# A change to a kernel

A Trainium2 kernel in raw Bass. Each change is traced through the code before it is run; then its result is given, and at the end why.

## The inputs

From the reference program:

~~~python
kernel_name = 'mk_macaron_d2_jaxref_r8_595ff7'
~~~

The reference program's inputs, by name, type and shape:

~~~text
L0_attn_x: float32 [4, 1024, 128]
L0_attn_Wq: float32 [128, 128]
L0_attn_Wk: float32 [128, 128]
L0_attn_Wv: float32 [128, 128]
L0_attn_Wo: float32 [128, 128]
L0_attn_norm_w: float32 [128]
L0_ffn_Wg: float32 [128, 8]
L0_ffn_W1: float32 [8, 128, 256]
L0_ffn_W2: float32 [8, 256, 128]
L1_attn_key_in: float32 [256, 4, 128]
L1_attn_value_in: float32 [256, 4, 128]
L1_attn_ln_g: float32 [128]
L1_attn_ln_b: float32 [128]
L1_attn_Wu: float32 [256, 128]
L1_attn_bu: float32 [256]
L1_attn_Wv: float32 [256, 128]
L1_attn_bv: float32 [256]
L1_attn_Wb: float32 [128, 128]
L1_attn_bb: float32 [128]
L1_attn_qqw: float32 [128]
L1_attn_qqb: float32 [128]
L1_attn_qkw: float32 [128]
L1_attn_qkb: float32 [128]
L1_attn_lqw: float32 [128]
L1_attn_lqb: float32 [128]
L1_attn_lkw: float32 [128]
L1_attn_lkb: float32 [128]
L1_attn_Wo: float32 [128, 256]
L1_attn_bo: float32 [128]
L1_attn_w_rel: float32 [127]
L1_ffn_Wr: float32 [8, 128]
L1_ffn_W1: float32 [8, 128, 512]
L1_ffn_b1: float32 [8, 512]
L1_ffn_W2: float32 [8, 512, 128]
L1_ffn_b2: float32 [8, 128]
~~~

## The kernel

This version passes the check below. Parts that the changes do not touch are left out, as marked.

~~~python
from contextlib import ExitStack
import concourse.bass as bass
from concourse import mybir
F32 = mybir.dt.float32
BF16 = mybir.dt.bfloat16
F16 = mybir.dt.float16
I32 = mybir.dt.int32
ALU = mybir.AluOpType
ACT = mybir.ActivationFunctionType
AX = mybir.AxisListType.X
ds = bass.ds
P = 128
E = 8
NMAX = 512
# ... lines 15 to 22 left out
def program(nc, d, out):
    B, L, D = d["x"].shape
    T = B * L
    NT = T // P
    NS = T // NMAX
    TPS = NMAX // P
# ... lines 29 to 35 left out
    with ctx:
        def sb(name, shape, dt=F32):
            return ctx.enter_context(nc.sbuf_tensor(name, shape, dt))
        def sem(name):
            return ctx.enter_context(nc.semaphore(name))
        def sems(stage, *names):
            return {n: sem(f"{stage}_{n}") for n in names}
# ... lines 43 to 56 left out
        bank = [ctx.enter_context(nc.psum_tensor(f"bank{i}", [P, NMAX], F32)) for i in range(8)]
# ... lines 58 to 63 left out
        arena = sb("arena", [P, 11520])
# ... lines 65 to 127 left out
        PART = NT // 2
# ... lines 129 to 146 left out
        ld = sems("load", "ident", "wr", "consts", "w0", "w2", "w1", "w1b", "consts2", "gla", "gau", "rows")
        pr = sems("prep", "pool", "wsum", "wc", "w0h", "w0l", "w1h", "w1l", "gla", "gau", "gau_mm", "rows")
# ... lines 149 to 153 left out
        def load_sync(sp):
# ... lines 155 to 170 left out
            for t, n in ((wqT, "wqT"), (wkT, "wkT"), (wvT, "wvT"), (woT, "woT"), (normw, "norm_w")):
                sp.dma_start(t[:], d[n]).then_inc(ld["gla"], 16)
# ... lines 173 to 188 left out
        def first_high(act):
            def cast(i):
                if i in (4, 5):
                    act.wait_ge(ld["w0"], LD_W0)
                    o = slice(E // 2 * (i - 4), E // 2 * (i - 3))
                    nc.scalar.activation(w1h0[:, o], st_w1_0[:, o], ACT.Copy).then_inc(pr["w0h"], 1)
                if i in (6, 7):
                    act.wait_ge(ld["w2"], 16 * E)
                    o = slice(E // 2 * (i - 6), E // 2 * (i - 5))
                    nc.scalar.activation(w2h0[:, o], st_w2_0[:, o], ACT.Copy).then_inc(pr["w0h"], 1)
            return cast
        def split_high(act):
            for st, hi, lo, (q, v) in splits:
                act.wait_ge(ld[q], v)
                for i in range(PIECES):
                    o = slice(SPLIT * i, SPLIT * (i + 1))
                    nc.scalar.activation(hi[:, o], st[:, o], ACT.Copy).then_inc(pr["w1h"], 1)
        def split_low(dve, which):
            st, hi, lo, loads = splits[which]
            for i in range(PIECES):
                o = slice(SPLIT * i, SPLIT * (i + 1))
                dve.wait_ge(pr["w1h"], PIECES * which + i + 1)
                nc.vector.tensor_tensor(lo[:, o], st[:, o], hi[:, o], ALU.subtract).then_inc(pr["w1l"], 1)
        def rows_pool(pool):
# ... lines 213 to 236 left out
            for q, part in ((0, a), (32, b), (64, f)):
                done(nc.gpsimd.tensor_copy(brows[q:q + E], part[q:q + E]))
# ... lines 239 to 250 left out
        def layernorm(src, dst, groups, raw=None, halves=False):
            by_pool = NS // 2 * (halves == "rows")
            s = layer_sems("ln", dict(stat=NT, chain=len(groups) * MOMENTS[1], scal=len(groups), norm=NT, turned=NS,
# ... lines 254 to 257 left out
            s.update(src=src, dst=dst, groups=[(a, b) for a, b in zip(at, at[1:])], raw=raw, halves=halves)
# ... lines 259 to 262 left out
        def moments_by_steps(dve, s, g):
            a, b = s["groups"][g]
            q, n = s.at("chain", g * MOMENTS[1])
# ... lines 266 to 311 left out
        def some_steps(chain):
            for _ in range(4):
                next(chain, None)
        def finish_steps(chain):
            for _ in chain:
                pass
        def norm0_vector(dve, s):
            chain = iter(())
            group = 0
            for b in range(B):
                dve.wait_ge(loaded[b], 16)
                for t in range(GROUP * b, GROUP * (b + 1)):
                    ln_stats(s, [t])
                    for _ in range(3):
                        next(chain, None)
# ... lines 327 to 331 left out
                if GROUP * (b + 1) == s["groups"][group][1]:
                    finish_steps(chain)
                    chain = moments_by_steps(dve, s, group)
                    group += 1
            finish_steps(chain)
# ... lines 337 to 340 left out
        def ln_halves(dve, s, blocks):
            for i in blocks:
                o = slice(NMAX * i, NMAX * (i + 1))
# ... lines 344 to 347 left out
        def ln_rows_pool(pool, s):
            for i in range(NS // 2, NS):
                tiles = slice(TPS * i, TPS * (i + 1))
# ... lines 351 to 353 left out
        def ln_rows(dve, s, blocks):
            for i in blocks:
                tiles = slice(TPS * i, TPS * (i + 1))
# ... lines 357 to 360 left out
        def ln_tensor(pe, s, after, early=None):
# ... lines 362 to 384 left out
        def ln_scalar(act, s, after=None, behind=None, early=None):
# ... lines 386 to 392 left out
            def evict(i):
                o = slice(NMAX * i, NMAX * (i + 1))
# ... lines 395 to 404 left out
            def rows(i):
                norms(i)
                if s["rows"]:
                    tiles = slice(TPS * i, TPS * (i + 1))
# ... lines 409 to 445 left out
        def over_e(a):
            return a.unsqueeze(2).to_broadcast([P, NT, E])
        def over_t(a):
            return a.unsqueeze(1).to_broadcast([P, NT, E])
# ... lines 450 to 479 left out
        def moe(stage, ln, index, FC, w1, w2, wr, bias, top2, order, lg=None):
# ... lines 481 to 489 left out
            s.update(ln=ln, FC=FC, w1=w1, w2=w2, wr=wr, bias=bias, top2=top2, index=index, order=order, K=K, tiles=n)
# ... lines 491 to 620 left out
        def moe_scalar(act, s, meanwhile=None, late=()):
            FC = s["FC"]
# ... lines 623 to 634 left out
            def plain(t, k):
                waits(t)
                for i in range(FC // 2):
                    o = slice(NMAX * i, NMAX * (i + 1))
# ... lines 639 to 641 left out
            def biased(t, k, e):
                waits(t)
                for u in range(FC):
                    o = slice(W * u, W * u + W)
# ... lines 646 to 662 left out
        WITHIN, TOTAL = NMAX - 2 * E, NMAX - E
# ... lines 664 to 673 left out
        def moe_vector(dve, s, early=None, late=None):
            FC, chain, K, tiles = s["FC"], s["route"], s["K"], s["tiles"]
            n = 0
            def done(ins):
                nonlocal n
                n += 1
                ins.then_inc(chain, 1)
                dve.wait_ge(chain, n)
# ... lines 682 to 689 left out
            def scaled():
# ... lines 691 to 707 left out
            else:
                i32 = lambda a: a.bitcast(I32)
                shifted()
                scaled()
                dve.wait_ge(*s.at("exp", 1))
                done(nc.vector.tensor_reduce(small[:, 1, :], v3(R_A), AX, ALU.add))
                done(nc.vector.reciprocal(small[:, 2, :], small[:, 1, :]))
# ... lines 715 to 726 left out
                for i in range(SEARCH):
# ... lines 728 to 730 left out
                    last.then_inc(chain, 1)
                    mark["counts"].append(n + 1)
                    nc.vector.tensor_tensor(i32(grid), i32(cand).unsqueeze(1).to_broadcast([P, 4, 4]),
                                            i32(bits[i % 2]).unsqueeze(2).to_broadcast([P, 4, 4]), ALU.bitwise_or)\
                        .then_inc(chain, 1)
                    nc.vector.tensor_scalar(i32(bits[1 - i % 2]), i32(bits[i % 2]), 2, None, ALU.logical_shift_right).then_inc(chain, 1)
                    n += 3
                    dve.wait_ge(chain, n)
                    dve.wait_ge(*s.at("count", i + 1))
                    done(nc.vector.scalar_tensor_tensor(kept, bank[7][:, 256:260].unsqueeze(1).to_broadcast([P, 4, 4]),
# ... lines 741 to 749 left out
                done(nc.vector.tensor_copy(thr_in[:], goal[0:E].unsqueeze(2).to_broadcast([E, 2, P])))
# ... lines 751 to 757 left out
                done(nc.vector.tensor_tensor(rt[:, R_W, :].rearrange("p (e t) -> p e t", e=E), eqb.rearrange("p (e t) -> p e t", e=E),
                                             bank[7][:, 260 + E:260 + 2 * E].unsqueeze(2).to_broadcast([P, E, NT]), ALU.mult))
# ... lines 760 to 773 left out
            A = ALIGN[K]
# ... lines 775 to 780 left out
            done(nc.vector.tensor_tensor(rt[:, R_C, :].rearrange("p (e t) -> p e t", e=E), inc.rearrange("p (e t) -> p e t", e=E),
                                         base.unsqueeze(2).to_broadcast([P, E, NT]), ALU.add))
# ... lines 783 to 793 left out
            for q in range(2 * K):
                k, part = q // 2, slice(PART * (q % 2), PART * (q % 2) + PART)
                if q >= 2:
                    dve.wait_ge(*s.at("inv", q - 1))
                lo, hi = (a[:, k, part].unsqueeze(1) for a in (slot_lo, slot_hi))
                nc.vector.tensor_tensor(lo_hot[q % 2], iota, lo.to_broadcast([P, P, PART]), ALU.is_equal)
                done(nc.vector.tensor_tensor(hi_hot[:, 0:tiles], iota[:, 0:tiles], hi.to_broadcast([P, tiles, PART]),
                                             ALU.is_equal))
                done(nc.vector.tensor_tensor(hi_tok[q % 2][:, 0:tiles], hi_hot[:, 0:tiles],
                                             token_no[:, part].unsqueeze(1).to_broadcast([P, tiles, PART]), ALU.mult))
                nc.vector.memset(srch[:, 23:24], 0.0).then_inc(s["onehot"], 1)
            pairs = s["pairs"]
            done(nc.vector.tensor_tensor(tcmp, starts[:, 2 if K == 1 else 0].unsqueeze(2).to_broadcast([1, UNITS, E]),
                                         end[0:1].unsqueeze(1).to_broadcast([1, UNITS, E]), ALU.is_ge))
# ... lines 808 to 813 left out
            if K == 2:
                scaled()
# ... lines 816 to 821 left out
            else:
# ... lines 823 to 825 left out
                done(nc.vector.reciprocal(small[:, 5, :], small[:, 0, :]))
# ... lines 827 to 847 left out
            def finish(t):
# ... lines 849 to 852 left out
                if s["bias"]:
# ... lines 854 to 856 left out
                    nc.vector.tensor_tensor(ysb[:, k % YRING], y, b2_all[:, ds(e, P)].unsqueeze(1).to_broadcast([P, 2, P]), ALU.add)\
# ... lines 858 to 877 left out
        def combine(dve, s, quad, next_stats, chain=iter(())):
            K, tiles = s["K"], s["order"][QUAD * quad:QUAD * (quad + 1)]
            gates = [small[:, 3, :], small[:, 4, :]]
            for k in range(K):
                for i, t in enumerate(tiles):
# ... lines 883 to 888 left out
                    if K == 1:
                        some_steps(chain)
# ... lines 891 to 896 left out
        def combine_all(dve, s, next_ln=None, last=None):
            if next_ln is None:
                for quad in range(NT // QUAD):
                    combine(dve, s, quad, None)
                return
            groups = next_ln["groups"]
            halves = ln_halves if next_ln["halves"] else ln_rows
            blocks = lambda g: halves(dve, next_ln, range(groups[g][0] // TPS, groups[g][1] // TPS))
            counted = 0
            def count(tiles):
                nonlocal counted
                ln_stats(next_ln, tiles)
                counted += len(tiles)
            def behind():
                for g, (a, b) in enumerate(groups[:-1]):
                    while counted < b:
                        yield
                    yield from moments_by_steps(dve, next_ln, g)
                    if 1 <= g < len(groups) - (1 if next_ln["rows"] else 2):
                        yield from blocks(g - 1)
            chain = behind()
            for quad in range(NT // QUAD):
                combine(dve, s, quad, count, chain)
            finish_steps(chain)
            lows = iter(()) if next_ln["rows"] else blocks(len(groups) - 3)
            for step, _ in enumerate(moments_by_steps(dve, next_ln, len(groups) - 1)):
                if step % 6 == 5:
                    next(lows, None)
            finish_steps(lows)
            if last is not None:
                last(dve)
            if not next_ln["rows"]:
                for g in (len(groups) - 2, len(groups) - 1):
                    finish_steps(blocks(g))
        def rows_sync(sp, s):
            rows = s["xdram"].rearrange("(t p) c -> p t c", p=P)
            for g in range(B):
                tiles = slice(GROUP * g, GROUP * (g + 1))
                if s["K"] == 1:
                    sp.wait_ge(*s["ln"].at("norm", GROUP * (g + 1)))
                    sp.dma_start(rows[:, tiles], xn[:, tiles]).then_inc(s["xrow"], 16)
                else:
                    sp.wait_ge(*(s["ln"].at("low", 2 * g + 2) if g < B // 2 else s["ln"].at("plow", 2 * g + 2 - NS // 2)))
                    sp.dma_start(rows[:, tiles], xhl[:, tiles]).then_inc(s["xrow"], 16)
        def moe_sync(sp, s):
            for t in range(s["pairs"]):
                sp.wait_ge(*s.at("y", RINGS["y"] + t + 1))
                sp.dma_start(s["ydram"][W * t:W * (t + 1)].rearrange("(j p) n -> p j n", p=P), ysb[:, t % YRING])\
                    .then_inc(ystored[t % YRING], 16)
        def moe_pool(pool, s, meanwhile=None):
            if s["ln"] is not None:
                pool.wait_ge(*s.at("xrow", 16 * B))
            else:
                for i in range(2):
                    pool.wait_ge(l6[f"xrow{i}"], 16 * (NJ // 2))
            pool.wait_ge(*s.at("idx", 1))
            for t in range(s["pairs"]):
                if t >= AHEAD:
                    pool.wait_ge(*s.at("turned", t - AHEAD + 1))
                for j in range(tiles_of(s["K"], t)):
                    tile = 2 * t + j
                    nc.gpsimd.indirect_dma_start(
                        out=s["xs"][:, 2 * (t % BODY) + j], out_offset=None, in_=s["xdram"],
                        in_offset=bass.IndirectOffsetOnAxis(ap=token[:, tile:tile + 1], axis=0))\
                        .then_inc(gathered[t % BODY], 16)
            if meanwhile is not None:
                meanwhile(pool)
            for r in range(YRING):
                pool.wait_ge(ystored[r], YSTORED[r][s["index"] + 1])
        def moe_bring_all(pool, s):
            for quad in range(NT // QUAD):
                moe_bring(pool, s, quad)
        def moe_bring(pool, s, quad):
            K = s["K"]
            for k in range(K):
                for i, t in enumerate(s["order"][QUAD * quad:QUAD * (quad + 1)]):
                    at = QUAD * (K * quad + k) + i
                    ring = FLIGHT if K == 1 else 2 * QUAD if s["order"] is by_steps else TOK
                    if at >= ring:
                        pool.wait_ge(*s.at("comb" if k == K - 1 else "half", QUAD * (quad - ring // (QUAD * K)) + i + 1))
                    nc.gpsimd.indirect_dma_start(
                        out=ytok[:, at % TOK], out_offset=None, in_=s["ydram"],
                        in_offset=bass.IndirectOffsetOnAxis(ap=slot_i[:, k, t:t + 1], axis=0))\
# ... lines 980 to 986 stand in the diff
        ga["f"] = arena[:, 4096:5120].rearrange("p (k n) -> p k n", k=2)
        ga["a"] = arena[:, 5120:6144].rearrange("p (k n) -> p k n", k=2)
        ga["c"] = arena[:, 6144:7168].rearrange("p (k n) -> p k n", k=2)
        ga["r"] = arena[:, 7168:8192].rearrange("p (k n) -> p k n", k=2)
        ga["k"] = arena[:, 8192:9216].rearrange("p (k n) -> p k n", k=2)
        for i, n in enumerate(("kt", "v", "am", "oT", "sq", "S", "pre")):
            o = 9216 + 256 * i
# ... lines 994 to 999 stand in the diff
        PAIR = 2 * P
        gy = xn
        def gla_queries(pe, ln):
            def queries(i):
                pe.wait_ge(*ln.at("copied", i + 1))
                pe.wait_ge(gl["qcopied"], i + 1)
                if i == 0:
                    pe.wait_ge(ld["gla"], LD_GLA)
                nc.tensor.matmul(bank[2 + i % 2][:], wqT[:], xnT[:, NMAX * i:NMAX * (i + 1)], start=True, stop=True)\
                    .then_inc(gl["q"], 1)
            return queries
        def gla_keys(pe, half):
            pe.wait_ge(gl["fused"], half + 1)
            nc.tensor.matmul(bank[7][:], wkT[:], xnT[:, NMAX * half:NMAX * (half + 1)], start=True, stop=True).then_inc(gl["f"], 1)
        def gla_first_keys(pe):
            def first():
                gla_keys(pe, 0)
                gla_keys(pe, 1)
            return first
        def gla_tensor(pe, ln):
            pe.wait_ge(*ln.at("high", NS))
            pe.wait_ge(pr["gla"], 4)
            A, KV, O, DS, Y = (bank[0], bank[1]), (bank[2], bank[3]), bank[4], bank[5], bank[6]
            pe.wait_ge(gl["qcopied"], NS + 2)
            def stage1(n):
                i = n % CH
                k, c, tok = i // TPS, slice(P * (i % TPS), P * (i % TPS) + P), slice(P * n, P * n + P)
                kv = KV[i % 2]
                pe.wait_ge(gl["act1"], n + 1)
                pe.wait_ge(*ln.at("low", n // TPS + 1))
                nc.tensor.matmul(kv[:, P:2 * P], xh[:, tok], wvh[:], start=True, stop=False)
                nc.tensor.matmul(kv[:, P:2 * P], xl[:, tok], wvh[:], start=False, stop=False)
                nc.tensor.matmul(kv[:, P:2 * P], xh[:, tok], wvl[:], start=False, stop=True)
                pe.wait_ge(gl["scaled"], n // 2 + 5)
                nc.tensor.transpose(kv[:, 0:P], ga["k"][:, k, c], ident).then_inc(gl["kv"], 1)
                pe.wait_ge(gl["am"], n + 1)
                nc.tensor.matmul(A[i % 2][:, 0:P], ga["k"][:, k, c], ga["qT"][:, tok], start=True, stop=True)\
                    .then_inc(gl["st1"], 1)
            def stage2(n):
                b, i = n // CH, n % CH
                tok = slice(P * n, P * n + P)
                pe.wait_ge(gl["act1"], n + 3)
                pe.wait_ge(gl["am"], n + 3)
                pe.wait_ge(gl["act2"], n + 1)
                last = nc.tensor.matmul(O[:, 0:P], ga["v"][:, i % 2], ga["am"][:, i % 2], start=True, stop=i == 0)
                if i > 0:
                    pe.wait_ge(gl["state"], UPD * b + i)
                if i < UPD:
                    update = nc.tensor.matmul(DS[:, 0:P], ga["kt"][:, i % 2], ga["v"][:, i % 2], start=True, stop=True)
                    update.then_inc(gl["update"], 1)
                if i > 0:
                    last = nc.tensor.matmul(O[:, 0:P], ga["S"][:, i % 2], ga["qT"][:, tok], start=False, stop=True)
                last.then_inc(gl["st2"], 1)
            def stage3(n):
                i = n % CH
                pe.wait_ge(gl["act2"], n + 2)
                pe.wait_ge(gl["ycopied"], n + 1)
                nc.tensor.matmul(Y[:, 0:P], ga["oT"][:, i % 2], woTn[:], start=True, stop=True)
                nc.tensor.matmul(Y[:, P + i:P + i + 1], ga["sq"][:, i % 2], ones_f[:, 0:1], start=True, stop=True)\
                    .then_inc(gl["y"], 1)
            for n in range(NT + 2):
                if n < NT:
                    stage1(n)
                if 1 <= n <= NT:
                    stage2(n - 1)
                if n >= 2:
                    stage3(n - 2)
                if n % TPS == 1 and n // TPS + 2 < 2 * B:
                    gla_keys(pe, n // TPS + 2)
        def gla_queries_scalar(act):
            def queries(i):
                act.wait_ge(gl["q"], i + 1)
                nc.scalar.activation(ga["qT"][:, NMAX * i:NMAX * (i + 1)], bank[2 + i % 2][:], ACT.Silu)\
                    .then_inc(gl["qcopied"], 1)
            return queries
        def gla_decay(act, half, k):
            act.wait_ge(gl["f"], half + 1)
            act.wait_ge(gl["scaled"], 2 * half + 2)
            nc.scalar.activation(ga["f"][:, k], bank[7][:], ACT.Sigmoid).then_inc(gl["fused"], 1)
            act.wait_ge(gl["fused"], half + 2)
            nc.scalar.activation(ga["a"][:, k], ga["f"][:, k], ACT.Sigmoid).then_inc(gl["a"], 1)
        def gla_first_decays(act):
            def first():
                warm(act, ACT.Sigmoid)
                gla_decay(act, 0, 0)
                gla_decay(act, 1, 1)
                warm(act, ACT.Silu)
            return first
        def gla_scalar(act, ln):
            warm(act, ACT.Sigmoid)
            def pre(n):
                b, i = n // CH, n % CH
                act.wait_ge(gl["ends"], 2 * b + 1 + (i >= TPS - 1))
                act.wait_ge(gl["state"], UPD * b + i)
                nc.scalar.activation(ga["pre"][:, i % 2], ga["S"][:, i % 2], ACT.Copy, scale=ga["ends"][:, i:i + 1])\
                    .then_inc(gl["pre"], 1)
            def copy1(n):
                act.wait_ge(gl["kv"], n + 1)
                act.wait_ge(gl["st2"], n + 1)
                nc.scalar.activation(ga["ktv"][:, n % 2], bank[2 + n % 2][:, 0:2 * P].rearrange("p (a f) -> p a f", a=2),
                                     ACT.Copy).then_inc(gl["act1"], 1)
            def copy2(n):
                act.wait_ge(gl["st2"], n + 3)
                act.wait_ge(gl["y"], n + 1)
                nc.scalar.activation(ga["oT"][:, n % 2], bank[4][:, 0:P], ACT.Copy)
                nc.scalar.activation(ga["sq"][:, n % 2], bank[4][:, 0:P], ACT.Square).then_inc(gl["act2"], 1)
            def copy3(n):
                act.wait_ge(gl["y"], n + 3)
                copy = nc.scalar.activation(gy[:, n, :], bank[6][:, 0:P], ACT.Copy)
                if n % CH == CH - 1:
                    copy = nc.scalar.activation(ga["ss"][:, n + 1 - CH:n + 1], bank[6][:, P:P + CH], ACT.Copy)
                copy.then_inc(gl["ycopied"], 1)
            for n in range(NT + 2):
                if 1 <= (n - 1) % CH < UPD and 0 <= n - 1 < NT:
                    pre(n - 1)
                if n < NT:
                    copy1(n)
                if 1 <= n <= NT:
                    copy2(n - 1)
                if n >= 2:
                    copy3(n - 2)
                if n % TPS == 1 and n // TPS + 2 < 2 * B:
                    gla_decay(act, n // TPS + 2, n // TPS % 2)
        def gla_pool(pool, meanwhile):
            c, r, f, kn = (ga[n] for n in ("c", "r", "f", "k"))
            cols = ga["c"].rearrange("p k n -> p (k n)")
            second_ends = cols.rearrange("p (j f) -> p j f", f=P)[:, :, P - 1]
            first_ends = cols.rearrange("p (j f) -> p j f", f=P)[:, :, HALF - 1]
            for b in range(B):
                for k in range(2):
                    half = 2 * b + k
                    q = ga["qT"][:, NMAX * half:NMAX * (half + 1)]
                    pool.wait_ge(gl["fused"], half + 2)
                    if half >= 2:
                        pool.wait_ge(gl["st1"], TPS * (half - 1))
                    nc.gpsimd.tensor_scalar(kn[:, k], f[:, k], -1.0, 1.0, ALU.mult, ALU.add).then_inc(gl["chain"], 1)
                    pool.wait_ge(gl["products"], half + 1)
                    o = slice(0, TPS - 1) if k == 0 else slice(TPS - 1, CH - 1)
# ... lines 1138 to 1154 stand in the diff
            finish_steps(meanwhile)
        def gla_credits(dve):
            for i, (q, v) in enumerate((("qcopied", 2), ("fused", 1), ("scaled", 4), ("act1", 2), ("am", 2),
# ... lines 1158 to 1169 stand in the diff
            dve.wait_ge(gl["a"], half + 1)
            starts = lambda ap: ap.rearrange("p (h f) -> p h f", f=HALF)[:, :, 0]
            if half:
                dve.wait_ge(gl["products"], half)
            nc.vector.tensor_copy(starts(ga["first"]), starts(ga["a"][:, k])).then_inc(gl["starts"], 1)
# ... lines 1175 to 1188 stand in the diff
                A, am = bank[n % 2], ga["am"][:, n % 2]
                dve.wait_ge(gl["st1"], n + 1)
                dve.wait_ge(gl["st2"], n + 1)
                nc.vector.tensor_tensor(am[0:HALF], A[0:HALF, 0:P], causal[0:HALF], ALU.mult)
                nc.vector.tensor_tensor(am[HALF:P, HALF:P], A[HALF:P, HALF:P], causal[HALF:P, HALF:P],
                                        ALU.mult).then_inc(gl["am"], 1)
            def state(n):
                b, i = n // CH, n % CH
                dve.wait_ge(gl["update"], UPD * b + i + 1)
                if i in (0, TPS - 1):
                    dve.wait_ge(gl["ends"], 2 * b + 1 + i // (TPS - 1))
                if i > 0:
                    dve.wait_ge(gl["pre"], (UPD - 1) * b + i)
                dve.wait_ge(gl["st2"], n + 2)
                following, end = ga["S"][:, (i + 1) % 2], ga["ends"][:, i:i + 1]
                if i > 0:
                    new = nc.vector.scalar_tensor_tensor(following, bank[5][:, 0:P], end, ga["pre"][:, i % 2],
                                                         ALU.mult, ALU.add)
                else:
                    new = nc.vector.tensor_scalar(following, bank[5][:, 0:P], end, None, ALU.mult)
                new.then_inc(gl["state"], 1)
            counted = 0
            def rms_by_steps(first, end):
                def done(ins):
                    nonlocal counted
                    counted += 1
                    ins.then_inc(gl["rs"], 1)
                ms, t, y, h, rs = (nwt[:, i, first:end] for i in (S_VAL, S_T, S_Y, S_B, S_RS))
                dve.wait_ge(gl["ycopied"], end + 1)
                done(nc.vector.tensor_scalar(ms, ga["ss"][:, first:end], 1.0 / P, 1e-6, ALU.mult, ALU.add))
                yield
                dve.wait_ge(gl["rs"], counted)
                done(nc.vector.tensor_scalar(t.bitcast(I32), ms.bitcast(I32), 1, None, ALU.logical_shift_right))
                yield
                dve.wait_ge(gl["rs"], counted)
                done(nc.vector.tensor_scalar(y.bitcast(I32), t.bitcast(I32), -1.0, float(0x5F3759DF), ALU.mult, ALU.add))
                yield
                for i in range(NEWTON):
                    dve.wait_ge(gl["rs"], counted)
                    done(nc.vector.tensor_tensor(t, y, y, ALU.mult))
                    yield
                    dve.wait_ge(gl["rs"], counted)
                    done(nc.vector.scalar_tensor_tensor(h, t, -0.5, ms, ALU.mult, ALU.mult))
                    yield
                    dve.wait_ge(gl["rs"], counted)
                    done(nc.vector.scalar_tensor_tensor(rs if i == NEWTON - 1 else y, h, 1.5, y, ALU.add, ALU.mult))
                    yield
                dve.wait_ge(gl["rs"], counted)
            def updates(g):
                first, end = next_ln["groups"][g]
                for t in range(first, end):
                    nc.vector.scalar_tensor_tensor(x[:, t, :], gy[:, t, :], nwt[:, S_RS, t:t + 1], x[:, t, :],
                                                   ALU.mult, ALU.add).then_inc(gl["add"], 1)
                    yield
                for t in range(first, end):
                    dve.wait_ge(gl["add"], t + 1)
                    ln_stats(next_ln, [t])
                    yield
            def by_turns(one, other):
                for _ in one:
                    yield
                    next(other, None)
                yield from other
            last = len(next_ln["groups"]) - 1
            ready = next_ln["groups"][last][0]
            def behind():
                yield from rms_by_steps(0, ready)
                yield from updates(0)
                for g in range(1, last):
                    yield from by_turns(moments_by_steps(dve, next_ln, g - 1), updates(g))
            chain = behind()
            for n in range(NT):
                mask(n)
                if n >= ready + 2:
                    next(chain)
                    next(chain)
# ... lines 1265 to 1272 stand in the diff
                    gla_products(dve, half + 1, (half + 1) % 2)
                if n >= ready + 2:
                    next(chain)
                    next(chain)
            for _ in range(4 * TPS):
                next(chain)
            finish_steps(by_turns(rms_by_steps(ready, NT), chain))
            finish_steps(by_turns(moments_by_steps(dve, next_ln, last - 1), updates(last)))
            finish_steps(moments_by_steps(dve, next_ln, last))
        NJ = L // P
        au = sems("gau", "stat", "chain", "scal", "norm", "moved", "turned", "copied", "high", "low", "b", "bs", "uvp", "uv",
                  "qkp", "qkc", "dve", "first", "z", "zt", "ztc", "o", "add", "rb", "sel", "rows")
        l6 = sems("logits6", "stat", "scal", "norm", "turned", "copied", "lg", "lgc", "hl", "xrow0", "xrow1")
        uv = arena[:, 0:4096].rearrange("p (k n f) -> p k n f", k=2, n=B)
        qk = arena[:, 4096:6144].rearrange("p (k n f) -> p k n f", k=2, n=B)
        bs = arena[:, 6144:7168].rearrange("p (k f) -> p k f", k=2)
        z = arena[:, 7168:9216].rearrange("p (k n f) -> p k n f", k=2, n=B)
        zT = arena[:, 9216:10240].rearrange("p (n c f) -> p n c f", n=B, c=2)
        junk = arena[:, 10240:11520].rearrange("p (a f) -> p a f", a=10)
        kern = sb("kern", [P, 4, 10])
        OFF = [0, 1, 3, 6]
        by_step = lambda ap: ap.rearrange("p (n j f) -> p j n f", n=B, f=P)
        x_step = x[:].rearrange("p (n j) f -> p j n f", n=B)
        step_tiles = lambda j: [NJ * n + j for n in range(B)]
        def gau_pool(pool):
            pool.wait_ge(ld["gau"], LD_GAU)
            for n in range(B):
                for i in range(2):
                    nc.gpsimd.tensor_scalar(rotqk[:, n, P * i:P * i + P], rot[:, n, :], cols[:, 3 + i:4 + i], 0.0,
                                            ALU.mult, ALU.add).then_inc(pr["gau"], 1)
                nc.gpsimd.tensor_copy(bias10[:, OFF[n]:OFF[n] + n + 1], wrel[:, 3 - n:4]).then_inc(pr["gau"], 1)
            nc.gpsimd.tensor_copy(wuvh[:], wuv).then_inc(pr["gau"], 1)
            pool.wait_ge(pr["gau"], 13)
            nc.gpsimd.tensor_tensor(wuvl[:], wuv, wuvh[:], ALU.subtract).then_inc(pr["gau"], 1)
        def gau_select(pool):
            nc.gpsimd.memset(rot_sel, 0.0).then_inc(au["sel"], 1)
            pool.wait_ge(au["sel"], 1)
            for i in range(2):
                nc.gpsimd.tensor_copy(rot_sel[:, i].rearrange("p (q f) -> p q f", q=3)[:, :, 0],
                                      cols[:, 5 + i:6 + i].to_broadcast([P, 3])).then_inc(au["sel"], 1)
        def gau_rows(pool):
            n = 0
            def done(ins):
                nonlocal n
                n += 1
                ins.then_inc(au["rows"], 1)
                pool.wait_ge(au["rows"], n)
            pool.wait_ge(au["rb"], 3)
            for k in range(BODY):
                pool.wait_ge(gathered[k], GATHERED[k][moe3["index"] + 1])
            done(nc.gpsimd.tensor_copy(rot_hi, rot_f))
            done(nc.gpsimd.tensor_copy(rot_rows[0:32], rot_hi[0:32]))
            done(nc.gpsimd.tensor_tensor(rot_f, rot_f, rot_hi, ALU.subtract))
            done(nc.gpsimd.tensor_copy(rot_hi, rot_f))
            done(nc.gpsimd.tensor_copy(rot_rows[32:64], rot_hi[32:64]))
            done(nc.gpsimd.tensor_tensor(rot_f, rot_f, rot_hi, ALU.subtract))
            done(nc.gpsimd.tensor_copy(rot_rows[64:BR], rot_f[64:BR]))
        GAU_ROWS = 7
        def gau_bias(pe):
            pe.wait_ge(au["sel"], 3)
            for n in range(B):
                for i in range(2):
                    last = nc.tensor.matmul(bank[2 + n // 2][0:BR, 256 * (n % 2) + P * i:256 * (n % 2) + P * i + P],
                                            rot_sel[:, i, :], rot[:, n, :], start=True, stop=True)
            last.then_inc(au["rb"], 1)
        def gau_scalar_bias(act):
            act.wait_ge(au["rb"], 1)
            for i in range(2):
                nc.scalar.activation(rot_f[:, NMAX * i:NMAX * (i + 1)], bank[2 + i][0:BR, :], ACT.Copy).then_inc(au["rb"], 1)
        def rows6_pool(pool, j):
            x6 = xn[:].rearrange("p (n j) f -> p j n f", n=B)[:, j]
            pool.wait_ge(l6["norm"], B * (j + 1))
            if j >= 2:
                pool.wait_ge(l6[f"xrow{j % 2}"], 16 * (j // 2))
            nc.gpsimd.tensor_copy(x6hl[:, j % 2, :, 0:P], x6).then_inc(l6["hl"], 1)
            pool.wait_ge(l6["hl"], 2 * j + 1)
            nc.gpsimd.tensor_tensor(x6hl[:, j % 2, :, P:2 * P], x6, x6hl[:, j % 2, :, 0:P], ALU.subtract)\
                .then_inc(l6["hl"], 1)
        def gau_rows_pool(pool, s):
            for j in range(NJ):
# ... lines 1353 to 1365 left out
        def gau_tensor(pe, router):
# ... lines 1367 to 1371 left out
            def values(j):
                pe.wait_ge(au["low"], j + 1)
                for n in range(B):
                    at = B * j + n
                    ps = bank[1 + n % 2][:]
                    tok = slice(P * j + L * n, P * j + L * n + P)
# ... lines 1378 to 1423 left out
            def outputs(j):
                if j >= 1:
                    pe.wait_ge(au["add"], j)
                nc.tensor.matmul(bank[7][:].rearrange("p (n f) -> p n f", n=B), ones_bf[0:BR, 0:P],
                                 borow.unsqueeze(1).to_broadcast([BR, B, P]), start=True, stop=False)
# ... lines 1429 to 1460 left out
        def gau_scalar(act):
# ... lines 1462 to 1494 left out
            def first_terms(j):
# ... lines 1496 to 1499 left out
                for n in (1, 2, 3, 0):
                    nc.scalar.activation(z[:, j % 2, n], uv[:, j % 2, 0, 0:EH], ACT.Copy,
                                         scale=kern[:, 3, OFF[n]:OFF[n] + 1]).then_inc(au["first"], 1)
# ... lines 1503 to 1548 left out
        def gau_vector(dve, s):
# ... lines 1550 to 1571 left out
            def scales_and_heads(five, six, j):
# ... lines 1573 to 1579 left out
                def moved(ins):
                    nonlocal chained
                    chained += 1
                    ins.then_inc(au["chain"], 1)
                def moments_so_far():
                    dve.wait_ge(au["chain"], chained)
# ... lines 1586 to 1591 left out
                def product(n):
                    return nc.vector.tensor_tensor(junk[:, OFF[n]:OFF[n] + n + 1],
                                                   qk[:, par, n, 0:P].unsqueeze(1).to_broadcast([P, n + 1, P]),
# ... lines 1595 to 1674 left out
                if mixing:
                    dve.wait_ge(au["first"], B * j + 1)
# ... lines 1677 to 1679 left out
                if mixing:
                    dve.wait_ge(au["first"], B * j + 2)
# ... lines 1682 to 1684 left out
                if mixing:
                    dve.wait_ge(au["first"], B * j + 3)
# ... lines 1687 to 1706 left out
                if mixing:
# ... lines 1708 to 1710 left out
                    dve.wait_ge(au["first"], B * (j + 1))
# ... lines 1712 to 1823 left out
def kernel(**inputs):
# ... lines 1825 to 1840 left out
    half = P // 2
# ... lines 1842 to 1853 left out
    PART = NT // 2
# ... lines 1855 to 1885 left out
~~~

## The check

Each version is built for the chip and then run in the instruction-level simulator with its race detector on. The run must end, and the outputs must be finite and agree with the reference within bounds. A version can fail by a data race, a semaphore race, a deadlock, NaN or inf, wrong values, a read of memory that it has not written, or a refusal by the build. The simulator fills memory that was never written with NaN and refuses most reads of bytes that still belong to an earlier tile.

## Change 1, to the kernel above

~~~diff
--- before.py
+++ after.py
@@ -980,7 +980,7 @@
                         .then_inc(brought[at % TOK], 16)
         CH = NT // B
         HALF = P // 2
-        gl = sems("gla", "q", "qcopied", "f", "fused", "a", "starts", "products", "inverses", "ends", "chain", "update", "pre", "scaled",
+        gl = sems("gla", "q", "qcopied", "f", "fused", "a", "starts", "products", "inverses", "suffixes", "ends", "chain", "update", "pre", "scaled",
                   "kv", "st1", "act1", "am", "st2", "state", "act2", "y", "ycopied", "rs", "add")
         ga = {}
         ga["qT"] = arena[:, 0:4096]
@@ -994,6 +994,8 @@
             ga[n] = arena[:, o:o + 256].rearrange("p (k n) -> p k n", k=2)
         ga["ktv"] = arena[:, 9216:9728].rearrange("p (a k n) -> p k a n", a=2, k=2)
         ga["first"] = arena[:, 11008:11520]
+        ga["last"] = sb("gla_last", [P, NMAX])
+        ga["re"] = sb("gla_re", [P, 2, NMAX // HALF])
         ga["ss"] = sb("gla_ss", [P, NT])
         ga["ends"] = sb("gla_ends", [P, CH])
         UPD = CH - 1
@@ -1138,17 +1140,18 @@
                     nc.gpsimd.tensor_tensor(ga["ends"][:, o], second_ends[:, o], first_ends[:, o.start + 1:o.stop + 1], ALU.mult)\
                         .then_inc(gl["ends"], 1)
                     nc.gpsimd.tensor_tensor(q, q, c[:, k], ALU.mult).then_inc(gl["chain"], 1)
+                    pool.wait_ge(gl["inverses"], half + 1)
+                    pool.wait_ge(gl["suffixes"], half + 2)
                     for piece in range(2):
                         o = slice(PAIR * piece, PAIR * (piece + 1))
-                        first = lambda v: v.rearrange("p (j h f) -> p j h f", h=2, f=HALF)[:, :, 0]
-                        middle = lambda v: first(v)[:, :, HALF - 1:HALF].to_broadcast([P, 2, HALF])
-                        q1, k1 = first(q[:, o]), first(kn[:, k, o])
-                        pool.wait_ge(gl["inverses"], 2 * half + piece + 1)
+                        part = lambda v, h: v.rearrange("p (j h f) -> p j h f", h=2, f=HALF)[:, :, h]
+                        ends = ga["re"][:, k, 4 * piece:4 * piece + 4].rearrange("p (j h) -> p j h", h=2)
+                        q1, k2 = part(q[:, o], 0), part(kn[:, k, o], 1)
                         pool.wait_ge(gl["chain"], 4 * half + 2 + piece)
                         nc.gpsimd.tensor_tensor(kn[:, k, o], kn[:, k, o], r[:, k, o], ALU.mult).then_inc(gl["chain"], 1)
-                        nc.gpsimd.tensor_tensor(q1, q1, middle(r[:, k, o]), ALU.mult)
+                        nc.gpsimd.tensor_tensor(q1, q1, ends[:, :, 0:1].to_broadcast([P, 2, HALF]), ALU.mult)
                         pool.wait_ge(gl["chain"], 4 * half + 3 + piece)
-                        nc.gpsimd.tensor_tensor(k1, k1, middle(c[:, k, o]), ALU.mult).then_inc(gl["scaled"], 1)
+                        nc.gpsimd.tensor_tensor(k2, k2, ends[:, :, 1:2].to_broadcast([P, 2, HALF]), ALU.mult).then_inc(gl["scaled"], 1)
                     pool.wait_ge(gl["scaled"], 2 * half + 6)
                     next(meanwhile, None)
                     next(meanwhile, None)
@@ -1158,12 +1161,15 @@
                                         ("act2", 1), ("st2", 2), ("y", 2), ("ycopied", 1))):
                 nc.vector.memset(credit[:, i:i + 1], 0.0).then_inc(gl[q], v)
         def gla_prepare(dve):
-            for ap in (ga["first"], ga["am"]):
+            for ap in (ga["first"], ga["am"], ga["last"][:]):
                 last = nc.vector.memset(ap, 0.0)
             last.then_inc(pr["gla"], 1)
             dve.wait_ge(ld["gla"], LD_GLA)
             nc.vector.tensor_copy(wvh[:], wvT[:]).then_inc(pr["gla"], 1)
             dve.wait_ge(pr["gla"], 2)
+            for k in range(2):
+                nc.vector.memset(ga["r"][:, k, NMAX - 1:NMAX], 1.0)
+            nc.vector.memset(ga["last"][:].rearrange("p (h f) -> p h f", f=HALF)[:, :, HALF - 1:HALF], 1.0).then_inc(gl["suffixes"], 1)
             nc.vector.tensor_tensor(wvl[:], wvT[:], wvh[:], ALU.subtract).then_inc(pr["gla"], 1)
             nc.vector.tensor_scalar(woTn[:], woT[:], normw[:, 0:1], None, ALU.mult).then_inc(pr["gla"], 1)
         def gla_products(dve, half, k):
@@ -1175,14 +1181,20 @@
             dve.wait_ge(gl["starts"], half + 1)
             nc.vector.tensor_tensor_scan(ga["c"][:, k], ga["a"][:, k], ga["first"], 1.0, ALU.mult, ALU.max)\
                 .then_inc(gl["products"], 1)
-        def gla_inverses(dve, half, k, piece):
-            o = slice(PAIR * piece, PAIR * (piece + 1))
+        def gla_inverses(dve, half, k):
             dve.wait_ge(gl["products"], half + 1)
-            nc.vector.reciprocal(ga["r"][:, k, o], ga["c"][:, k, o]).then_inc(gl["inverses"], 1)
+            ends = ga["c"][:, k].rearrange("p (h f) -> p h f", f=HALF)[:, :, HALF - 1]
+            nc.vector.reciprocal(ga["re"][:, k], ends).then_inc(gl["inverses"], 1)
+        def gla_suffixes(dve, half, k):
+            backwards = lambda ap: ap[:, ::-1]
+            dve.wait_ge(gl["suffixes"], half + 1)
+            nc.vector.tensor_tensor_scan(backwards(ga["r"][:, k, 0:NMAX - 1]), backwards(ga["a"][:, k, 1:NMAX]),
+                                         backwards(ga["last"][:, 0:NMAX - 1]), 1.0, ALU.mult, ALU.max)\
+                .then_inc(gl["suffixes"], 1)
         def gla_first_products(dve):
             gla_products(dve, 0, 0)
-            gla_inverses(dve, 0, 0, 0)
-            gla_inverses(dve, 0, 0, 1)
+            gla_inverses(dve, 0, 0)
+            gla_suffixes(dve, 0, 0)
             gla_products(dve, 1, 1)
         def gla_vector(dve, next_ln):
             def mask(n):
@@ -1265,8 +1277,9 @@
                 if n >= 1 and (n - 1) % CH < UPD:
                     state(n - 1)
                 half, i = n // TPS + 1, n % TPS
-                if half < 2 * B and i in (0, 1):
-                    gla_inverses(dve, half, half % 2, i)
+                if half < 2 * B and i == 0:
+                    gla_inverses(dve, half, half % 2)
+                    gla_suffixes(dve, half, half % 2)
                 if half + 1 < 2 * B and i == TPS - 1:
                     if half % 2:
                         dve.wait_ge(gl["ends"], half + 1)
~~~

### Trace

1. The diff, in order.
 - `gl` gains a semaphore `suffixes`.
 - New SBUF tensors: `gla_last` [128, 512] F32 and `gla_re` [128, 2, 8] F32.
 - `gla_pool`: waits on `inverses` ≥ half+1 and `suffixes` ≥ half+2 replace the per-piece `inverses` wait. `q1` is multiplied by `ends[:, :, 0:1]`, and the second half `k2` by `ends[:, :, 1:2]`; the `k1` multiply by `c` is gone.
 - `gla_prepare`: zeroes `last`, sets column 511 of both `r` planes to 1.0, and sets the half-ends of `last` to 1.0, incrementing `suffixes`.
 - `gla_inverses` becomes one 8-column reciprocal per half. `gla_suffixes` is a backward scan into `r`.
 - The calls in `gla_first_products` and `gla_vector` follow (i == 0 only).

2. Is the arithmetic unchanged? Let c be the prefix product inside 64 columns. The old code gave q1 = q·c/c_end1, k1 = k·c_end1/c and k2 = k/c. Now r[t] should be the product of a[t+1..end], which is c_end/c[t]. Then k1 = k·r is the old k1, and k2 = k·r·(1/c_end2) = k/c is the old k2. `q1` takes 1/c_end1 from `re`. All three agree.

3. Does the scan produce that r? Each step is state = max(state·data0, data1), starting from 1.0. The first trip writes r[510] from a[511] and last[510] = 0, so r[510] = a[511]; r[511] = 1 comes from the memset. A middle trip, r[447]: r[448]·a[448] is below 1 and last[447] = 1 (447 = 64·7−1), so r[447] = 1. Next, r[446] = a[447]. The last trip, r[0] = r[1]·a[1]. Lengths match: outputs 0:511, inputs 1:512, `last` 0:511, all 511 long. `a` is the sigmoid of a sigmoid, so it lies between 0.5 and 0.74. The smallest c_end is about 0.5^64 ≈ 5e-20 and its reciprocal about 2e19, so neither overflows F32.

4. Index of `re`: `ends` in `gla_inverses` picks c columns 63, 127, ..., 511, eight values. Piece 0 takes 0:4 and piece 1 takes 4:8, viewed as (j, h): h=0 is a first half and h=1 a second half. `part` views 256 columns as (2, 2, 64), so the broadcast to [P, 2, 64] fits.

5. `suffixes` values. `gla_prepare` gives 1. `gla_suffixes(0)` waits for 1 and gives 2; Pool at half 0 waits for half+2 = 2. For half 1 the call at n=0 waits for 2 and gives 3, and Pool waits for 3. The last half, 2B−1, waits for 2B and gives 2B+1, which is Pool's target. Every increment is on Vector, and each scan waits for the previous count, so no different pair of increments can satisfy a wait. `inverses` counts one per half: 1 at half 0, 2B at the end, matching half+1.

6. Do Vector's new reads wait for their writers? The Trainium skill's VectorE page warns that a read-after-write on that engine needs a semaphore. The zeroing of `last` is the final memset of the loop and increments `pr["gla"]`; `dve.wait_ge(pr["gla"], 2)` stands before the strided write of ones. `dve.wait_ge(gl["suffixes"], half + 1)` stands before the scan. `gla_inverses` waits for `products` ≥ half+1. `a` was awaited in `gla_products` for the same half, earlier in Vector's program. The unsignalled `r[:, k, 511]` memsets precede the signalled one on Vector's strict FIFO, and Pool reads them only after two later Vector completions.

7. Can a scan overwrite `r` or `re` while Pool reads them? At n = 4(h−1) the writes for half h follow `mask(n)`, which waits for `st1` ≥ 4h−3. `stage1(4(h−1))` waited for `scaled` ≥ 2(h−1)+5, credit 4 included, which is piece 0 of half h−1. Pool passed `pool.wait_ge(gl["scaled"], 2 * half + 6)` for half h−2 before that, so both pieces' readers in h−2 are finished. Columns 256:511 of `r` are now written at i == 0 rather than i == 1; this bound covers the whole plane.

8. `a` has a new late reader. ScalarE's `gla_decay(h+2)` overwrites plane k of `a` after `act.wait_ge(gl["scaled"], 2 * half + 2)`, that is 2h+6. That count needs both pieces of half h, and Pool waited for suffix count h+2 before either. The scan has therefore read `a` by then. `c` is rewritten by `gla_products(h+2)` at n%4 == 3, after `mask(n)` needing piece 1 of half h, which follows both the reciprocal and Pool's reads.

9. Pool's chain counts: per half, kn adds 1, q·c adds 2, and each piece's k·r adds one more. Piece 0 waits for 4h+2, then 4h+3; piece 1 for 4h+3, then 4h+4. `k2` thus reads finished k·r values, and `q1` follows the finished q·c. `scaled` still gets two per half. `r` and `re` are covered by the two hoisted waits; the removed `middle(c)` carried no wait of its own.

10. Could the hoisted waits deadlock? Pool at half h needs the scan issued at n = 4(h−1), which needs only `mask(4(h−1))`, and so piece 0 of half h−1. Half 0 and half 1's products are issued in `gla_first_products`. No cycle closes. `gla_prepare` must precede the first scan; its call is in left-out lines, but `gla_products` already reads the `first` that it zeroes.

11. Are the operands legal? Both scan inputs and the output start at partition 0, so there is no quadrant mismatch. The step is −1 along the free dimension, an ordinary element step. The Pool operands are all in SBUF. No PSUM is touched.

12. `r[:, k, 511]` is arena columns 7679 and 8191, now written as early as `gla_prepare`. Could an earlier arena user still hold them, or write them afterwards? The other printed arena names of this stage avoid them (`c` ends at 7168, `k` starts at 8192), and gau's `z` comes later in the file. The earlier users and the call site are left out, so this stays open. The same function already writes the arena's `first` and `am`, which shows only that those columns are free.

13. Space: 2048 + 64 bytes per partition more, and one more semaphore. The totals cannot be formed from the printed lines.

14. No fault follows from the printed lines. The riskiest new accesses are the early memset of r's last column, which no printed line settles, and the scan's read of `a`, closed by `act.wait_ge(gl["scaled"], 2 * half + 2)` together with Pool's `suffixes` wait. The forecast is that the version should pass, with an arena race or a space refusal as the remaining risk.

Verdict before the run: it passes the check (chance of passing: 77 in 100).

### Result

The version passed the check. It also gave the right result on a Trainium2 chip.

## Why change 1 passed

A near version failed with a data race:

~~~text
RaceCondition: Single-core race (core 0)
WRITE(arena) without proper synchronization with prior op WRITE(arena) which is DVE instruction #549, but this WRITE is only synchronized with DVE instructions through #548.
Prior Instruction I-3246 : DVE Reciprocal wait:S[gla_products]>=1 out=[dt.float32@arena_set+7168:[[11520, 128], [1, 256]]] in=[dt.float32@arena_set+6144:[[11520, 128], [1, 256]]]  update:S[gla_inverses]++1
[cut]
~~~

From that version to this one (the hunks that bear on the fault; 3 others are left out):

~~~diff
--- before.py
+++ after.py
@@ -981,5 +981,5 @@
         CH = NT // B
         HALF = P // 2
-        gl = sems("gla", "q", "qcopied", "f", "fused", "a", "starts", "products", "inverses", "ends", "chain", "update", "pre", "scaled",
+        gl = sems("gla", "q", "qcopied", "f", "fused", "a", "starts", "products", "inverses", "suffixes", "ends", "chain", "update", "pre", "scaled",
                   "kv", "st1", "act1", "am", "st2", "state", "act2", "y", "ycopied", "rs", "add")
         ga = {}
@@ -995,4 +995,6 @@
         ga["ktv"] = arena[:, 9216:9728].rearrange("p (a k n) -> p k a n", a=2, k=2)
         ga["first"] = arena[:, 11008:11520]
+        ga["last"] = sb("gla_last", [P, NMAX])
+        ga["re"] = sb("gla_re", [P, 2, NMAX // HALF])
         ga["ss"] = sb("gla_ss", [P, NT])
         ga["ends"] = sb("gla_ends", [P, CH])
@@ -1139,15 +1141,16 @@
                         .then_inc(gl["ends"], 1)
                     nc.gpsimd.tensor_tensor(q, q, c[:, k], ALU.mult).then_inc(gl["chain"], 1)
+                    pool.wait_ge(gl["inverses"], half + 1)
+                    pool.wait_ge(gl["suffixes"], half + 2)
                     for piece in range(2):
                         o = slice(PAIR * piece, PAIR * (piece + 1))
-                        first = lambda v: v.rearrange("p (j h f) -> p j h f", h=2, f=HALF)[:, :, 0]
-                        middle = lambda v: first(v)[:, :, HALF - 1:HALF].to_broadcast([P, 2, HALF])
-                        q1, k1 = first(q[:, o]), first(kn[:, k, o])
-                        pool.wait_ge(gl["inverses"], 2 * half + piece + 1)
+                        part = lambda v, h: v.rearrange("p (j h f) -> p j h f", h=2, f=HALF)[:, :, h]
+                        ends = ga["re"][:, k, 4 * piece:4 * piece + 4].rearrange("p (j h) -> p j h", h=2)
+                        q1, k2 = part(q[:, o], 0), part(kn[:, k, o], 1)
                         pool.wait_ge(gl["chain"], 4 * half + 2 + piece)
                         nc.gpsimd.tensor_tensor(kn[:, k, o], kn[:, k, o], r[:, k, o], ALU.mult).then_inc(gl["chain"], 1)
-                        nc.gpsimd.tensor_tensor(q1, q1, middle(r[:, k, o]), ALU.mult)
+                        nc.gpsimd.tensor_tensor(q1, q1, ends[:, :, 0:1].to_broadcast([P, 2, HALF]), ALU.mult)
                         pool.wait_ge(gl["chain"], 4 * half + 3 + piece)
-                        nc.gpsimd.tensor_tensor(k1, k1, middle(c[:, k, o]), ALU.mult).then_inc(gl["scaled"], 1)
+                        nc.gpsimd.tensor_tensor(k2, k2, ends[:, :, 1:2].to_broadcast([P, 2, HALF]), ALU.mult).then_inc(gl["scaled"], 1)
                     pool.wait_ge(gl["scaled"], 2 * half + 6)
                     next(meanwhile, None)
@@ -1176,15 +1182,18 @@
             nc.vector.tensor_tensor_scan(ga["c"][:, k], ga["a"][:, k], ga["first"], 1.0, ALU.mult, ALU.max)\
                 .then_inc(gl["products"], 1)
-        def gla_inverses(dve, half, k, piece):
-            o = slice(PAIR * piece, PAIR * (piece + 1))
+        def gla_inverses(dve, half, k):
             dve.wait_ge(gl["products"], half + 1)
-            if piece == 1:
-                a_r = ga["a"][:, k, 1:512][:, ::-1]
-                nc.vector.tensor_tensor_scan(ga["r"][:, k, 0:511][:, ::-1], a_r, ga["first"][:, 0:511], 1.0, ALU.mult, ALU.max)
-            nc.vector.reciprocal(ga["r"][:, k, o], ga["c"][:, k, o]).then_inc(gl["inverses"], 1)
+            ends = ga["c"][:, k].rearrange("p (h f) -> p h f", f=HALF)[:, :, HALF - 1]
+            nc.vector.reciprocal(ga["re"][:, k], ends).then_inc(gl["inverses"], 1)
+        def gla_suffixes(dve, half, k):
+            backwards = lambda ap: ap[:, ::-1]
+            dve.wait_ge(gl["suffixes"], half + 1)
+            nc.vector.tensor_tensor_scan(backwards(ga["r"][:, k, 0:NMAX - 1]), backwards(ga["a"][:, k, 1:NMAX]),
+                                         backwards(ga["last"][:, 0:NMAX - 1]), 1.0, ALU.mult, ALU.max)\
+                .then_inc(gl["suffixes"], 1)
         def gla_first_products(dve):
             gla_products(dve, 0, 0)
-            gla_inverses(dve, 0, 0, 0)
-            gla_inverses(dve, 0, 0, 1)
+            gla_inverses(dve, 0, 0)
+            gla_suffixes(dve, 0, 0)
             gla_products(dve, 1, 1)
         def gla_vector(dve, next_ln):
~~~

The riskiest place is `ga["r"]`, which Vector rewrites for each half. In the near version `gla_inverses` with piece 0 wrote a reciprocal into columns 0:256 of r. For piece 1 a scan then wrote `ga["r"][:, k, 0:511]` with no wait on `inverses` between them. The message names that reciprocal, I-3246, out at +7168 with 256 columns, as DVE #549, and says that the later write is ordered only through #548. The later write is cut off; it is likely that scan, the next write to those columns. Its only wait, `products`, was already met.

The rule is in the message and on the VectorE page: issue order on Vector does not stand in for a semaphore. The message shows it for two writes, the page for a read after a write.

Here the reciprocal goes to its own tensor, `ga["re"][:, k]`, so in a half only the scan writes columns 0:511. Scans are chained by `dve.wait_ge(gl["suffixes"], half + 1)`, and Pool's `pool.wait_ge(gl["suffixes"], half + 2)` orders its reads behind the scan. The original kernel had no such overlap: its two reciprocals covered 0:256 and 256:512.

The trace in hindsight. The forecast was right. Steps 5 to 8 decided it: counts of `suffixes`, Vector's waits, and readers finished before r, `re`, `a` and c are rewritten. Step 10 is false where it says the scan "needs only `mask(4(h−1))`": `state(n - 1)` also stands before the call. At n = 4, `state(3)` waits for `ends` ≥ 2, which Pool gives in half 1 before its hoisted waits, so no cycle follows. Step 9 miscounts where it says "q·c adds 2": q·c adds one and brings the count to 4h+2, so the waits it lists are right. Step 8 is incomplete about c: for an even half h, Pool's `ends` product of half h+1 still reads column 511 of that plane through `second_ends`, and the unchanged `dve.wait_ge(gl["ends"], half + 1)` before `gla_products`, not `mask(n)`, orders that read before the rewrite. The pass settles for the check the doubts of steps 12 and 13 about r's last column and space, both resting on left-out lines; the chip run gave the right result.

To carry over. When a scan joins or replaces another Vector writer of the same buffer, list every pair of overlapping writes and find the semaphore wait between them, since Vector's program order was not accepted as one.
